# A change to a kernel

A Trainium2 kernel in raw Bass. Each change is traced through the code before it is run; then its result is given, and at the end why.

## The inputs

From the reference program:

~~~python
kernel_name = 'mk_flamingo_gated_d1_seqx_r2_ac3e38'
~~~

The reference program's inputs, by name, type and shape:

~~~text
x: float32 [2, 2048, 512]
ctx_768: float32 [2, 77, 384]
mask_BxS2_bf1: bool [2, 77]
g_xattn: float32 [1]
g_ffn: float32 [1]
L0_xattn_Wq: float32 [512, 512]
L0_xattn_Wk: float32 [384, 512]
L0_xattn_Wv: float32 [384, 512]
L0_xattn_Wo: float32 [512, 512]
L0_ffn_clip_x: float32 [1]
L0_ffn_clip_down: float32 [1]
L0_ffn_w_gate: float32 [1408, 512]
L0_ffn_w_up: float32 [1408, 512]
L0_ffn_w_down: float32 [512, 1408]
~~~

## The kernel

This version passes the check below. Parts that the changes do not touch are left out, as marked.

~~~python
from contextlib import ExitStack
import concourse.bass as bass
from concourse import mybir
F32 = mybir.dt.float32
F32R = mybir.dt.float32r
BF16 = mybir.dt.bfloat16
I8 = mybir.dt.int8
I32 = mybir.dt.int32
U8 = mybir.dt.uint8
ACT = mybir.ActivationFunctionType
ALU = mybir.AluOpType
X = mybir.AxisListType.X
RMAX = bass.bass_isa.ReduceOp.max
P = 128
B = 2
S = 2048
D = 512
KD = D // P
C = 384
KC = C // P
M = 77
H = 16
HD = D // H
HG = P // HD
NT = B * S // P
I = 1408
KI = I // P
HH = H // 2
HW = HH * M
GW = HG * M
KB = -(-HW // P)
VW = HD + 1
# ... lines 33 to 35 left out
NG = B * S // G
NS = 4
EPS = 1e-5
QMAX = 127.0
SCALE = HD ** -0.5
def heads_of(k):
    return P * k // M, (min(P * k + P, HW) - 1) // M
SLOT0 = [sum(heads_of(j)[1] - heads_of(j)[0] + 1 for j in range(k)) for k in range(KB + 1)]
ROWS = [min(P, HW - P * k) for k in range(KB)]
CHUNKS = [(0, 4), (4, 8), (8, 2 * KB)]
def flamingo_block(nc, x, ctx_in, mask, g_xattn, g_ffn, Wq, Wk, Wv, Wo, clip_x, clip_down,
                   w_gate, w_up, w_down, out):
    x_v = x.rearrange("b (t p) d -> p (b t) d", p=P)
# ... lines 49 to 51 left out
    with top:
        def tensors(stack):
            def sb(name, shape, dt=F32):
                return stack.enter_context(nc.sbuf_tensor("sb_" + name, shape, dt))
            def pb(name, shape, dt=F32):
                return stack.enter_context(nc.psum_tensor("ps_" + name, shape, dt))
            def sem(name):
                return stack.enter_context(nc.semaphore(name))
            return sb, pb, sem
        sb, _, sem = tensors(top)
        x1 = sb("x1", [P, NT, D])
        wgu = sb("wgu", [P, 2, KD, I], BF16)
        identf = sb("identf", [P, P])
        identb = sb("identb", [P, P], BF16)
        rs2 = sb("rs2", [P, NT])
        nb2 = sb("nb2", [P, NT])
        xmax = sb("xmax", [P, NT])
        swgu = sb("swgu", [P, 2 * KI])
        swd = sb("swd", [P, KD])
        mhalf = sb("mhalf", [P, 1])
# ... lines 72 to 78 stand in the diff
        with attn:
            sb, _, sem = tensors(attn)
            wq_hi = sb("wq_hi", [P, KD, D], F32R)
            wq_lo = sb("wq_lo", [P, KD, D], F32R)
            xT_hi = [sb(f"xT_hi{i}", [P, KD, 2 * P], F32R) for i in range(2)]
            xT_lo = [sb(f"xT_lo{i}", [P, KD, 2 * P], F32R) for i in range(2)]
# ... lines 85 to 88 left out
            k_hi = sb("k_hi", [P, B, KD, GW], F32R)
            k_lo = sb("k_lo", [P, B, KD, GW], F32R)
            vblk = sb("vblk", [P, B, 2, SLOT0[KB], VW])
            work = ExitStack()
            with work:
                sb, pb, sem = tensors(work)
                sg_e = sb("sg_e", [P, 2])
# ... lines 96 to 123 left out
                p_p = [pb(f"p{i}", [P, 4, P]) for i in range(2)]
                p_ob = pb("o", [P, 512])
                p_o = p_ob[:, 0:HH * VW].rearrange("p (h d) -> p h d", h=HH)
                p_y = pb("y", [P, D])
                LATE = NT - 2 * (KC + KD)
                wk_raw = x1[:, LATE:LATE + KC, :]
                wv_raw = x1[:, LATE + KC:LATE + 2 * KC, :]
                wq_raw = x1[:, LATE + 2 * KC:LATE + 2 * KC + KD, :]
                wo_raw = x1[:, LATE + 2 * KC + KD:NT, :]
                c_sb = prob[0][0:M, :, :].rearrange("p a n -> p (a n)")[:, 0:B * C]\
                    .rearrange("p (b c) -> p b c", b=B)
                cTs = prob[1][:, :, :].rearrange("p a n -> p (a n)")
# ... lines 136 to 160 stand in the diff
                l_wq = sem("l_wq")
                l_wo = sem("l_wo")
                l_v = sem("l_v")
                l_x = [sem(f"l_x{i}") for i in range(6)]
# ... lines 165 to 175 stand in the diff
                v_klo = sem("v_klo")
                v_wq = sem("v_wq")
                v_wo = sem("v_wo")
                a_tg = sem("a_tg")
                a_khi = sem("a_khi")
                a_wq = sem("a_wq")
# ... lines 182 to 192 left out
                v_zero = sem("v_zero")
# ... lines 194 to 240 left out
                def row(n):
                    return x1[:, span(n), :].rearrange("p a d -> p (a d)")
# ... lines 243 to 251 left out
                @block.sync
                def _(sp):
                    def weights(k):
                        return k.rearrange("(k p) n -> p k n", p=P)
                    def rows(w):
                        if w:
# ... lines 258 to 273 stand in the diff
                            r0, r1 = max(P * k, M * h), min(P * k + P, M * h + M, HW)
                            sp.dma_start(vblk[r0 - P * k:r1 - P * k, :, :, SLOT0[k] + h - head0, :],
                                         v_sb[r0 - M * h:r1 - M * h, :, h:H:HH, :]).then_inc(l_v, 16)
                    rows(1)
                    sp.dma_start(wo_raw, weights(Wo)).then_inc(l_wo, 16)
                    sp.dma_start(x1[:, 8:12, :], x_v[:, 8:12, :]).then_inc(l_x[3], 16)
                    for w in range(2, NW):
                        rows(w)
                @block.gpsimd
                def _(pool):
                    def deviation(n, t):
                        mv, rs, nb = mv1[t % 2], rs1[t % 2], nb1[t % 2]
                        wait(pool, v_st, n + 1)
                        wait(pool, g_nb, n)
                        wait(pool, a_xn, n - 1)
                        pool.tensor_tensor(ve[:, :], mv[:, 1:2], eps[:, :], ALU.add).then_inc(g_self, 1)
                        pool.tensor_tensor(nmean[:, :], mv[:, 0:1], minus[:, :], ALU.mult).then_inc(g_self, 1)
                        wait(pool, g_self, 3 * n + 2)
                        pool.tensor_tensor(rs[:, :], ve[:, :], mhalf[:, :], ALU.pow).then_inc(g_self, 1)
                        wait(pool, g_self, 3 * n + 3)
                        pool.tensor_tensor(nb[:, :], nmean[:, :], rs[:, :], ALU.mult).then_inc(g_nb, 1)
                    def deviation2(m):
                        wait(pool, v_st2, m + 1)
                        wait(pool, g_nb2, m)
                        pool.tensor_tensor(ve2[:, :], mvt[:, 1:2], eps[:, :], ALU.add).then_inc(g_self2, 1)
                        pool.tensor_tensor(nmean2[:, :], mvt[:, 0:1], minus[:, :], ALU.mult).then_inc(g_self2, 1)
# ... lines 300 to 302 left out
                        pool.tensor_tensor(nb2[:, span(m)], nmean2[:, :], rs2[:, span(m)], ALU.mult)\
                            .then_inc(g_nb2, 1)
                    def slot(n, t):
                        if runs(n + 5, NT):
                            deviation(n + 5, t + 5)
                        if runs(n - 3, NT):
                            deviation2(n - 3)
                        if runs(n, NW):
                            wait(pool, v_wam, n + 1)
                            wait(pool, v_wi8, n + 1)
                            wait(pool, t_wT, n)
                            pool.tensor_tensor(swgu[:, span(n)], w_am[:, :], step[:, :], ALU.mult).then_inc(g_sc, 1)
                            pool.tensor_copy(w_bf[:, :], w_i8[:, :]).then_inc(g_wbf, 1)
                    pool.memset(identf[:, :], 0.0).then_inc(g_zero, 1)
# ... lines 317 to 332 stand in the diff
                def _(act):
                    def normalise(n, t):
                        wait(act, g_nb, n + 1)
                        wait(act, t_x, n)
                        act.activation(xn[:, :], x1[:, span(n), :].rearrange("p a d -> p (a d)"), ACT.Identity,
                                       bias=nb1[t % 2][:, :], scale=rs1[t % 2][:, :]).then_inc(a_xn, 1)
                    def x_part(n, t):
                        wait(act, t_x, n + 1)
                        wait(act, t_q, n - t % 2 - 2)
                        act.copy(xT_hi[t // 2][:, :, t % 2 * P:(t % 2 + 1) * P], p_x[:, :, :]).then_inc(a_xhi, 1)
                    def q_part(m, t):
                        wait(act, t_q, m + 1)
                        wait(act, t_s, 2 * (m - t % 2) - 4)
                        act.copy(q_hi[t // 2][:, t % 2 * 2:t % 2 * 2 + 2, :], p_q[:, :, :]).then_inc(a_qhi, 1)
                    def slot(n, t):
                        if runs(n - 2, NT):
# ... lines 349 to 351 left out
                            act.copy(oT(n - 2)[0], p_x[:, :, :]).then_inc(a_ohi, 1)
                        if isinstance(n, int) and n == 1:
                            act.wait_ge(l_v, 16 * SLOT0[KB])
                        for c, (k0, k1) in enumerate(CHUNKS):
                            if c == 2 and runs(n - 4, NT):
                                wait(act, g_nb2, n - 3)
                                wait(act, v_xmax, n - 3)
                                act.activation(xabs[:, :], row(n - 4), ACT.Abs, bias=nb2[:, span(n - 4)],
                                               scale=rs2[:, span(n - 4)]).then_inc(a_abs, 1)
                            if runs(n - 1, NT):
                                wait(act, t_p, 3 * (n - 1) + c + 1)
                                wait(act, t_o, 2 * (n - 1) - (c == 0))
                                act.copy(pT[:, k0:k1, :], p_p[c % 2][:, 0:k1 - k0, :]).then_inc(a_p, 1)
                        if runs(n - 1, NW):
                            wait(act, t_wT, n)
                            w = n - 1
                            act.copy(wgu[:, span(w // KI), :, span(w % KI * P, P)]
                                     .rearrange("p a k i -> p (a k) i"),
                                     p_x[:, :, 0:P // 2].bitcast(BF16)).then_inc(a_wT, 1)
                        for half in range(2):
                            if runs(n, NT):
                                wait(act, v_sub, 2 * n + half + 1)
                                act.activation(prob[t % 2][:, half, :], prob[t % 2][:, half, :], ACT.Exp,
                                               scale=SCALE).then_inc(a_exp, 1)
                            if half == 0 and runs(n + 2, NT):
                                q_part(n + 2, (t + 2) % 4)
                        if runs(n + 4, NT):
                            x_part(n + 4, t)
                        if runs(n + 5, NT):
                            normalise(n + 5, t + 5)
                        if isinstance(n, int) and n == 1:
# ... lines 383 to 423 stand in the diff
                @block.vector
                def _(dve):
                    def stats(n):
                        dve.bn_stats(bn1[:, :], x1[:, span(n), :].rearrange("p a d -> p (a d)")).then_inc(v_bn, 1)
                    def stats_end(n, t):
                        dve.bn_aggr(mv1[t % 2][:, :], bn1[:, :]).then_inc(v_st, 1)
                    def stats_both(n):
                        wait(dve, v_st, n)
                        stats(n)
                        wait(dve, v_bn, n + 1)
                        wait(dve, g_nb, n - 1)
                        stats_end(n, n)
                    def x_part(n, t):
                        wait(dve, a_xhi, n + 1)
                        wait(dve, t_q, n - t % 2 - 2)
                        cols = slice(t % 2 * P, (t % 2 + 1) * P)
                        dve.tensor_tensor(xT_lo[t // 2][:, :, cols], p_x[:, :, :],
                                          xT_hi[t // 2][:, :, cols].bitcast(F32), ALU.subtract).then_inc(v_xlo, 1)
                    def q_part(m, t):
                        wait(dve, a_qhi, m + 1)
                        wait(dve, t_s, 2 * (m - t % 2) - 4)
                        chunks = slice(t % 2 * 2, t % 2 * 2 + 2)
                        dve.tensor_tensor(q_lo[t // 2][:, chunks, :], p_q[:, :, :],
                                          q_hi[t // 2][:, chunks, :].bitcast(F32), ALU.subtract).then_inc(v_qlo, 1)
                    def half_scores():
                        return p_s[:, :, 0:GW].rearrange("p g (h m) -> p g h m", h=HG)
                    def scores_max(n, half):
                        wait(dve, t_s, 2 * n + half + 1)
                        wait(dve, v_sub, 2 * n + half)
                        dve.tensor_reduce(smax[:, half, :].rearrange("p (g h) -> p g h", g=2), half_scores(), X,
                                          ALU.max).then_inc(v_max, 1)
                    def scores_sub(n, t, half):
                        wait(dve, v_max, 2 * n + half + 1)
                        wait(dve, t_p, 3 * (n - 1))
                        dve.tensor_tensor(
                            prob[t % 2][:, half, :].rearrange("p (g h m) -> p g h m", g=2, h=HG), half_scores(),
                            smax[:, half, :].rearrange("p (g h) -> p g h", g=2).unsqueeze(3)
                            .broadcast_to([P, 2, HG, M]), ALU.subtract).then_inc(v_sub, 1)
                    def outputs_rec(n, half):
                        wait(dve, t_o, 2 * n + half + 1)
                        wait(dve, v_o, 2 * n + half)
                        dve.reciprocal(rden[:, half, :], p_o[:, :, HD]).then_inc(v_rec, 1)
                    def outputs_norm(n, half):
                        wait(dve, v_rec, 2 * n + half + 1)
                        wait(dve, t_oT, n)
                        dve.tensor_tensor(o_sb[:, half * HH * HD:(half + 1) * HH * HD]
                                          .rearrange("p (h d) -> p h d", h=HH), p_o[:, :, 0:HD],
                                          rden[:, half, :].unsqueeze(2).broadcast_to([P, HH, HD]), ALU.mult)\
                           .then_inc(v_o, 1)
                    def out_part(m):
# ... lines 474 to 477 left out
                        dve.tensor_tensor(o_lo, p_x[:, :, :], o_hi.bitcast(F32), ALU.subtract).then_inc(v_olo, 1)
                    def slot(n, t):
# ... lines 480 to 484 left out
                        if runs(m, NT):
                            wait(dve, t_y, m + 1)
                            dve.tensor_tensor(row(m), y_bank(m), row(m), ALU.add).then_inc(v_x1, 1)
# ... lines 488 to 491 left out
                        if isinstance(n, int) and n == 0:
                            stats_both(5)
                            dve.tensor_scalar(sg_1[:, :], sg_e[:, :], 1.0, None, ALU.add).then_inc(v_sig, 1)
# ... lines 495 to 503 left out
                        if runs(n, NW):
                            wait(dve, d_w, 16 * n + 16)
                            wait(dve, g_sc, n)
                            dve.tensor_reduce(w_am[:, :], w_in[:, :], X, ALU.max, apply_absolute_value=True)\
# ... lines 508 to 520 left out
                        if runs(n, NW):
                            wait(dve, v_winv, n + 1)
                            wait(dve, g_wbf, n)
                            dve.tensor_scalar(w_i8[:, :], w_in[:, :], w_inv[:, :], QMAX, ALU.mult, ALU.mult)\
# ... lines 525 to 527 left out
                        if isinstance(n, int) and n == 2:
                            dve.wait_ge(a_wo, 1)
                            dve.tensor_tensor(wo_lo[:, :, :], wo_raw, wo_hi[:, :, :].bitcast(F32),
                                              ALU.subtract).then_inc(v_wo, 1)
                        if runs(n - 4, NT):
                            wait(dve, a_abs, n - 3)
                            dve.tensor_reduce(xmax[:, span(n - 4)], xabs[:, :], X, ALU.max).then_inc(v_xmax, 1)
                        if runs(n + 2, NT):
                            q_part(n + 2, (t + 2) % 4)
                        if runs(n + 6, NT):
                            wait(dve, v_st, n + 6)
                            if isinstance(n, int) and n + 6 == 8:
                                dve.wait_ge(l_x[3], 16)
                            if isinstance(n, int) and n + 6 == 9:
                                dve.wait_ge(l_x[4], 16)
                            if isinstance(n, int) and n + 6 == NT - KD:
                                dve.wait_ge(l_x[5], 16)
# ... lines 545 to 548 left out
                        if runs(n - 1, NT):
                            outputs_norm(n - 1, 1)
                        if runs(n + 6, NT):
                            wait(dve, v_bn, n + 7)
                            wait(dve, g_nb, n + 5)
                        if runs(n + 4, NT):
# ... lines 555 to 634 stand in the diff
                    def three(o, hi, lo, rhi, rlo, first, last):
                        pe.matmul(o, hi, rhi, start=first, stop=False)
                        pe.matmul(o, hi, rlo, start=False, stop=False)
                        return pe.matmul(o, lo, rhi, start=False, stop=last)
                    def x_transpose(n):
                        wait(pe, a_xn, n + 1)
                        wait(pe, v_xlo, n)
                        for k in range(KD):
                            last = pe.transpose(p_x[:, k, :], xn[:, k * P:(k + 1) * P], identf[:, :])
                        last.then_inc(t_x, 1)
                    def queries(m, t, part):
                        if part == 0:
                            wait(pe, v_xlo, m - t % 2 + 2)
                            wait(pe, v_qlo, m)
                        g = t % 2 * 2 + part
                        cols = slice(g * P, (g + 1) * P)
                        xh, xl = xT_hi[t // 2], xT_lo[t // 2]
                        for k in range(KD):
                            last = three(p_q[:, part, :], wq_hi[:, k, cols], wq_lo[:, k, cols],
                                         xh[:, k, :], xl[:, k, :], k == 0, k == KD - 1)
                        if part:
                            last.then_inc(t_q, 1)
                    def scores(n, t, half):
# ... lines 658 to 660 left out
                        rows = slice(t % 2 * P, (t % 2 + 1) * P)
                        for i in range(2):
                            g = 2 * half + i
                            qh, ql = q_hi[t // 2][:, g, rows], q_lo[t // 2][:, g, rows]
# ... lines 665 to 667 left out
                            pe.matmul(s, qh, keys(k_hi), start=True, stop=False)
                            pe.matmul(s, qh, keys(k_lo), start=False, stop=False)
                            last = pe.matmul(s, ql, keys(k_hi), start=False, stop=True)
                        last.then_inc(t_s, 1)
                    def prob_transpose(n, t, c):
                        wait(pe, a_exp, 2 * n + (1 if c == 0 else 2))
                        wait(pe, a_p, 3 * n + (0, -1, 1)[c])
                        if isinstance(n, int) and n == 0:
                            pe.wait_ge(v_zero, 1)
                        k0, k1 = CHUNKS[c]
                        for k in range(k0, k1):
                            half, j = divmod(k, KB)
                            last = pe.transpose(p_p[c % 2][0:ROWS[j], k - k0, :],
                                                prob[t % 2][:, half, P * j:P * j + ROWS[j]], identf[:, :])
                        last.then_inc(t_p, 1)
                    def outputs(n, half):
# ... lines 684 to 686 left out
                        for j in range(KB):
                            first, end = heads_of(j)
                            rows = slice(0, ROWS[j])
# ... lines 690 to 696 left out
                    def keep_warm(times):
                        for _ in range(times):
                            last = pe.matmul(p_q[:, 0, 0:P], identf[:, :], identf[:, :], start=True, stop=True)
                        last.then_inc(t_warm, 1)
# ... lines 701 to 721 left out
                    def slot(n, t):
# ... lines 723 to 729 left out
                        if runs(n + 2, NT):
                            queries(n + 2, (t + 2) % 4, 0)
                        ending = isinstance(n, int) and NT - 2 <= n <= NT
                        if ending:
                            keep_warm(4)
# ... lines 735 to 750 left out
                        if runs(n + 2, NT):
                            queries(n + 2, (t + 2) % 4, 1)
                        if ending:
                            keep_warm(3)
                        if runs(n - 1, NT):
                            outputs(n - 1, 1)
                        if runs(n + 4, NT):
                            wait(pe, v_olo, n - 1)
                            wait(pe, a_wT, n if not isinstance(n, int) else min(n, NW))
                            x_transpose(n + 4)
                        if isinstance(n, int) and n == NT:
                            keep_warm(4)
# ... lines 763 to 799 stand in the diff
            sb, _, sem = tensors(ffn)
            wdT = sb("wdT", [P, KI, D], BF16)
            h = sb("h", [P, NS * TG, KI, P])
            hmax = sb("hmax", [P, NG * KI])
            h_out = [sem(f"h_out{i}") for i in range(NS)]
            up = ExitStack()
            with up:
# ... lines 807 to 869 left out
                def _(sp):
                    for r in range(KD):
                        sp.dma_start(wd_raw[:, r, :], w_down[r * P:(r + 1) * P, :]).then_inc(l_wd[r], 16)
                    for g in range(NG - NS):
                        sp.wait_ge(v_h, KI * (g + 1))
# ... lines 875 to 877 left out
                    for g in range(NG - NS):
                        sp.wait_ge(h_out[g], 16)
# ... lines 880 to 888 left out
                def _(act):
                    def quantise(n, t):
                        wait(act, c_xqb, n - 1)
                        act.activation(xq8[t % 2][:, :], x1[:, span(n), :].rearrange("p a d -> p (a d)"), ACT.Identity,
                                       bias=nbq[:, span(n)], scale=rsq[:, span(n)]).then_inc(a_xq8, 1)
                    def place(n, j, t):
                        wait(act, t_t, n + 1)
                        act.copy(xqT[j][:, :, t * P:(t + 1) * P], p_t[t % 2][:, 0:KD, :]).then_inc(c_xqT, 1)
                    def down_part(u):
                        c = wd_chunk(u - 1)
                        if c is not None:
# ... lines 900 to 903 left out
                            act.copy(wd_bf[c % 2][:, 0:n], wd_i8[c % 2][:, 0:n]).then_inc(a_wdb, 1)
# ... lines 905 to 911 left out
                    def group(g, j, slot):
                        for i in range(KI):
# ... lines 914 to 916 left out
                            act.activation(silu[(j * KI + i) % 2][:, :, :].rearrange("p t n -> p (t n)"), p_g[(j * KI + i) % 2][:, :], ACT.Silu,
                                           scale=sgu[:, i:i + 1]).then_inc(a_silu, 1)
# ... lines 919 to 928 left out
                    act.activation(warm[:, :], eps[:, :], ACT.Silu).then_inc(a_warm, 1)
# ... lines 930 to 935 left out
                def _(dve):
                    dve.tensor_reduce(am1[:, :], xmax[:, :], X, ALU.max).then_inc(v_am, 1)
# ... lines 938 to 943 left out
                    dve.tensor_scalar(rsq[:, :], rs2[:, :], sxi[:, :], None, ALU.mult).then_inc(v_sx, 1)
                    dve.tensor_scalar(nbq[:, :], nb2[:, :], sxi[:, :], None, ALU.mult).then_inc(v_sx, 1)
                    dve.tensor_scalar(sgu[:, :], swgu[:, :], sx[:, :], None, ALU.mult).then_inc(v_sx, 1)
                    dve.wait_ge(v_sx, 5)
                    def down_part(u):
# ... lines 949 to 957 left out
                        if k == 1:
                            dve.wait_ge(v_wd, steps)
                            dve.tensor_reduce(wd_max[:, r:r + 1], wd_am[:, r, :], X, ALU.max).then_inc(v_wd, 1)
# ... lines 961 to 964 left out
                        if k >= 2:
                            c, cols = wd_chunk(u), wd_cols(k - 2)
# ... lines 967 to 969 left out
                            dve.tensor_scalar(wd_i8[c % 2][:, 0:cols.stop - cols.start], wd_raw[:, r, cols],
                                              wd_inv[:, r:r + 1], QMAX, ALU.mult, ALU.mult).then_inc(v_wd8, 1)
                    def group(g, j, slot):
# ... lines 973 to 976 left out
                        for i in range(KI):
# ... lines 978 to 981 left out
                            dve.scalar_tensor_tensor(steps_h, p_u[(j * KI + i) % 2][:, :, :],
                                                     sgu[:, KI + i:KI + i + 1], silu[(j * KI + i) % 2][:, :, :],
                                                     ALU.mult, ALU.mult).then_inc(v_h, 1)
# ... lines 985 to 1002 left out
                def _(pe):
# ... lines 1004 to 1009 left out
                    def group(g, j, slot):
                        wait(pe, c_xqT, g * TG + TG)
                        for i in range(KI):
                            u = g * KI + i
                            for what, banks, free, done in ((0, p_g, a_silu, t_g), (1, p_u, v_h, t_u)):
# ... lines 1015 to 1019 left out
                                last.then_inc(done, 1)
# ... lines 1021 to 1038 left out
            with down:
# ... lines 1040 to 1043 left out
                spare, spare_up = [wgu[:, i, :, :].rearrange("p k i -> p (k i)").bitcast(F32) for i in range(2)]
# ... lines 1045 to 1071 left out
                def _(sp):
                    with sp.Fori(0, 2) as r:
                        for k in range(RT):
                            v = r * RT + k
                            sp.wait_ge(g_out, v + 1)
                            sp.dma_start(out_v[:, span((v + RT) % NT), :].rearrange("p a d -> p (a d)"),
                                         yd[k % NY]).then_inc(o_out[k % NY], 16)
                    for i in range(NY):
                        sp.wait_ge(o_out[i], 16 * (2 * RT // NY))
                @block.gpsimd
                def _(pool):
# ... lines 1083 to 1085 left out
                    def add(v, k):
                        pool.wait_ge(v_yd, v + KD + 1)
                        pool.tensor_tensor(yd[k], yd[k], x1[:, span((v + RT) % NT), :].rearrange("p a d -> p (a d)"),
                                           ALU.add).then_inc(g_out, 1)
# ... lines 1090 to 1095 left out
                def _(act):
                    for v in range(2 * RT):
# ... lines 1098 to 1100 left out
                        act.copy(hq[v % 4][:, :, :], h8[v % 2][:, :, :]).then_inc(a_hq, 1)
# ... lines 1102 to 1105 left out
                def _(dve):
                    dve.tensor_reduce(hm1[:, :], hmax[:, :], X, ALU.max).then_inc(v_hm, 1)
# ... lines 1108 to 1116 left out
                    def quantise(v, k):
                        wait(dve, a_hq, v - 1)
                        dve.tensor_scalar(h8[k % 2][:, :, :], h[:, k, :, :], shi[:, :], None,
                                          ALU.mult).then_inc(v_h8, 1)
# ... lines 1121 to 1127 left out
                    dve.tensor_scalar(dscale[:, :], p_d[:, :, :].rearrange("p k n -> p (k n)"), sh[:, :],
                                      tg[:, 1:2], ALU.mult, ALU.mult).then_inc(v_sh, 1)
# ... lines 1130 to 1140 left out
                    dve.tensor_tensor(yd[NY - 1], yd[NY - 1], x1[:, RT - 1, :], ALU.add).then_inc(g_out, 1)
                @block.tensor
                def _(pe):
                    def keep_warm(times):
                        for _ in range(times):
                            last = pe.matmul(p_z[3][:, :], wdT[:, 0, 0:P], wdT[:, 0, :], start=True, stop=True)
                        last.then_inc(t_warm, 1)
# ... lines 1148 to 1182 left out
~~~

## The check

Each version is built for the chip and then run in the instruction-level simulator with its race detector on. The run must end, and the outputs must be finite and agree with the reference within bounds. A version can fail by a data race, a semaphore race, a deadlock, NaN or inf, wrong values, a read of memory that it has not written, or a refusal by the build. The simulator fills memory that was never written with NaN and refuses most reads of bytes that still belong to an earlier tile. The race detector takes semaphore waits and drains, with what follows from them, as order. Queue order serves between TensorE's matmuls and transposes, except in the row-tile case below; on another engine it does not order a compute instruction's write after an earlier compute instruction's read, whatever the distance. It also counts as data races, when nothing orders them, two engines on one PSUM bank and 32-partition quadrant, reads included; two matmuls from different row tiles of one tiling mode into one bank and quadrant; and two Pool instructions in which different Q7 cores both read or both write the same 16 partitions, the cores being counted from each operand's start partition. A wait on an engine's compute instruction covers its earlier compute instructions. Most reads of SBUF or PSUM bytes last written under another tensor's name are refused, padding included.

## Change 1, to the kernel above

~~~diff
--- before.py
+++ after.py
@@ -72,7 +72,6 @@
         eps = sb("eps", [P, 1])
         minus = sb("minus", [P, 1])
         step = sb("step", [P, 1])
-        gates = sb("gates", [P, 4])
         tg = sb("tg", [P, 2])
         sig = sb("sig", [P, 2])
         attn = ExitStack()
@@ -136,25 +135,33 @@
                 cT = cTs[:, 0:KC * B * M].rearrange("p (k b m) -> p k b m", k=KC, b=B)
                 cK = cTs[:, KC * B * M:2 * KC * B * M].rearrange("p (k b m) -> p k b m", k=KC, b=B)
                 spare = wgu[:, 1, :, :].rearrange("p k i -> p (k i)").bitcast(F32)
-                pick = spare[:, 5 * B * M:(5 + KC) * B * M].rearrange("p (k b m) -> p k b m", k=KC, b=B)
-                ramp_i, ramp, keep, drop, first = [
+                ramp_i, ramp, rampk, drop, pickw = [
                     spare[:, i * B * M:(i + 1) * B * M].rearrange("p (b m) -> p b m", b=B) for i in range(5)]
                 ramp_i = ramp_i.bitcast(I32)
-                small = spare[:, 8 * B * M:]
+                kc_hi, kc_lo = [spare[:, (5 + 4 * i) * B * M:(9 + 4 * i) * B * M].bitcast(F32R)
+                                .rearrange("p (b g m) -> p b g m", b=B, g=KD) for i in range(2)]
+                small = spare[:, 13 * B * M:]
                 rank, none = small[:, 0:B], small[:, B:2 * B]
-                keepT = small[0:M, 2 * B:3 * B]
-                c_0 = small[:, 3 * B:(3 + KC) * B].rearrange("p (k b) -> p k b", k=KC)
-                mask_u = small[:, P:2 * P].bitcast(U8)[:, 0:B * M].rearrange("p (b m) -> p b m", b=B)
-                maskT_u = small[0:M, 2 * P:3 * P].bitcast(U8)[:, 0:B]
+                keepT, firstT, rankT, kept = [small[0:M, (2 + i) * B:(3 + i) * B] for i in range(4)]
+                rampT_i, rampT = small[:, 6 * B:6 * B + 1].bitcast(I32), small[:, 6 * B + 1:6 * B + 2]
+                gate_row = small[0:1, 8 * B:8 * B + 4]
+                ones_row = small[0:1, P:2 * P]
+                mask_row = small[0:1, 2 * P:2 * P + B * M]
+                mask_u = small[0:1, 4 * P:5 * P].bitcast(U8)[:, 0:B * M]
                 v_sb = pT[0:M, :, :].rearrange("p a n -> p (a n)")[:, 0:B * H * VW]\
                     .rearrange("p (b h d) -> p b h d", b=B, h=H)
                 p_c = p_y[:, 0:KC * B * M].rearrange("p (k b m) -> p k b m", k=KC, b=B)
+                p_ck = p_p[0][:, :, :].rearrange("p k n -> p (k n)")[:, 0:KC * B * M]\
+                    .rearrange("p (k b m) -> p k b m", k=KC, b=B)
+                p_m = p_ob[:, 0:B * M].rearrange("p (b m) -> p b m", b=B)
+                p_mT = p_ob[0:M, 2 * P:2 * P + B]
+                p_gate = p_ob[:, 3 * P:3 * P + 4]
                 p_k = p_s[:, :, :].rearrange("p i (g n) -> p i g n", g=2)
                 p_v = [a[:, :, :].rearrange("p k n -> p (k n)") for a in p_p]
                 t_warm = sem("t_warm")
                 l_small = sem("l_small")
                 l_mask = sem("l_mask")
-                l_maskT = sem("l_maskT")
+                l_k = sem("l_k")
                 l_ctx = sem("l_ctx")
                 l_wk = sem("l_wk")
                 l_wv = sem("l_wv")
@@ -165,11 +172,18 @@
                 g_zero = sem("g_zero")
                 g_id = sem("g_id")
                 idb = sem("idb")
+                g_ramp = sem("g_ramp")
+                t_m = sem("t_m")
+                t_gate = sem("t_gate")
                 t_c = sem("t_c")
+                t_ck = sem("t_ck")
+                v_row = sem("v_row")
+                v_pick = sem("v_pick")
+                a_dummy = sem("a_dummy")
+                a_c = sem("a_c")
                 t_k = sem("t_k")
                 t_v = sem("t_v")
                 v_mask = sem("v_mask")
-                v_c = sem("v_c")
                 v_ck = sem("v_ck")
                 v_sig = sem("v_sig")
                 v_v = sem("v_v")
@@ -258,16 +272,22 @@
                             sp.wait_ge(v_wi8, w)
                         src = (w_gate if w < KI else w_up)[w % KI * P:(w % KI + 1) * P, :]
                         sp.dma_start(w_in[:, :], src).then_inc(d_w, 16)
+                    sp.dma_start(x1[:, 0:2, :], x_v[:, 0:2, :]).then_inc(l_x[0], 16)
                     sp.dma_start(c_sb, ctx_in.rearrange("b m c -> m b c")).then_inc(l_ctx, 16)
-                    sp.dma_start(x1[:, 0:2, :], x_v[:, 0:2, :]).then_inc(l_x[0], 16)
                     sp.dma_start(wk_raw, weights(Wk)).then_inc(l_wk, 16)
                     sp.dma_start(wq_raw, weights(Wq)).then_inc(l_wq, 16)
                     sp.dma_start(x1[:, 2:4, :], x_v[:, 2:4, :]).then_inc(l_x[1], 16)
                     sp.dma_start(wv_raw, weights(Wv)).then_inc(l_wv, 16)
                     sp.dma_start(x1[:, 4:8, :], x_v[:, 4:8, :]).then_inc(l_x[2], 16)
                     rows(0)
+                    sp.wait_ge(g_zero, 8)
+                    for kc, k_blk, done in ((kc_hi, k_hi, a_khi), (kc_lo, k_lo, v_klo)):
+                        sp.wait_ge(done, 1)
+                        for j in range(HG):
+                            rows_j = slice(HD * j, HD * j + HD)
+                            sp.dma_start(k_blk[rows_j, :, :, M * j:M * j + M].bitcast(F32).rearrange("p b g m -> p (b g) m"),
+                                         kc[rows_j, :, :, :].bitcast(F32).rearrange("p b g m -> p (b g) m")).then_inc(l_k, 16)
                     sp.wait_ge(v_v, 2 * B)
-                    sp.wait_ge(g_zero, 9)
                     for k in range(KB):
                         head0, head1 = heads_of(k)
                         for h in range(head0, head1 + 1):
@@ -317,16 +337,23 @@
                     pool.wait_ge(g_zero, 1)
                     pool.affine_select(out=identf[:, :], in_=identf[:, :], compare_op=ALU.not_equal, fill=1.0,
                                        base=0, pattern=[[-1, P]], channel_multiplier=1).then_inc(g_id, 1)
-                    pool.iota(ramp_i[:, :, :], [[0, B], [-1, M]], M, 0).then_inc(g_zero, 1)
+                    pool.memset(ones_row, 1.0).then_inc(g_ramp, 1)
+                    pool.memset(eps[:, :], EPS).then_inc(g_zero, 1)
+                    pool.iota(ramp_i[:, :, :], [[0, B], [-1, M]], M, 0).then_inc(g_ramp, 1)
+                    pool.iota(rampT_i, [[0, 1]], M, -1).then_inc(g_ramp, 1)
                     pool.memset(mhalf[:, :], -0.5).then_inc(g_zero, 1)
-                    pool.memset(eps[:, :], EPS).then_inc(g_zero, 1)
                     pool.memset(minus[:, :], -1.0).then_inc(g_zero, 1)
                     pool.memset(step[:, :], 1.0 / QMAX).then_inc(g_zero, 1)
+                    pool.wait_ge(g_ramp, 3)
+                    pool.tensor_copy(ramp[:, :, :], ramp_i[:, :, :]).then_inc(g_ramp, 1)
+                    pool.tensor_copy(rampT, rampT_i).then_inc(g_ramp, 1)
                     pool.memset(k_hi[:, :, :, :].bitcast(F32), 0.0).then_inc(g_zero, 1)
+                    pool.wait_ge(g_zero, 6)
+                    for n in range(2):
+                        deviation(n, n)
                     pool.memset(k_lo[:, :, :, :].bitcast(F32), 0.0).then_inc(g_zero, 1)
                     pool.memset(vblk[:, :, :, :, :], 0.0).then_inc(g_zero, 1)
-                    pool.wait_ge(g_zero, 9)
-                    for n in range(5):
+                    for n in range(2, 5):
                         deviation(n, n)
                     tile_slots(pool, slot)
                 @block.scalar
@@ -383,41 +410,38 @@
                             act.wait_ge(l_wo, 16)
                             act.copy(wo_hi[:, :, :], wo_raw).then_inc(a_wo, 1)
                             act.wait_ge(t_v, B)
-                            act.wait_ge(v_wq, 1)
+                            act.wait_ge(v_wq, KD)
                             act.dma_start(x1[:, 12:NT - KD, :], x_v[:, 12:NT - KD, :]).then_inc(l_x[4], 16)
                         if isinstance(n, int) and n == 2:
                             act.wait_ge(v_wo, 1)
                             act.dma_start(x1[:, NT - KD:NT, :], x_v[:, NT - KD:NT, :]).then_inc(l_x[5], 16)
-                    def bcast(a):
-                        return a.rearrange("(a n) -> a n", a=1).broadcast_to([P, 1])
-                    act.dma_start(mask_u[:, :, :], mask.rearrange("(a b) m -> a b m", a=1)
-                                  .broadcast_to([P, B, M])).then_inc(l_mask, 16)
-                    for b in range(B):
-                        act.dma_start(maskT_u[:, b:b + 1], mask[b:b + 1, :].rearrange("b m -> m b"))\
-                           .then_inc(l_maskT, 16)
+                    act.dma_start(mask_u, mask.rearrange("(a b) m -> a (b m)", a=1)).then_inc(l_mask, 16)
                     for i, a in enumerate((g_xattn, g_ffn, clip_x, clip_down)):
-                        act.dma_start(gates[:, i:i + 1], bcast(a)).then_inc(l_small, 16)
+                        act.dma_start(gate_row[:, i:i + 1], a.rearrange("(a n) -> a n", a=1)).then_inc(l_small, 16)
+                    act.wait_ge(g_zero, 2)
+                    act.activation(sg_e[:, 0:1], eps[:, :], ACT.Exp).then_inc(a_dummy, 1)
+                    act.wait_ge(t_c, 1)
+                    act.copy(cT, p_c).then_inc(a_c, 1)
                     normalise(0, 0)
                     x_part(0, 0)
                     normalise(1, 1)
+                    x_part(1, 1)
                     act.wait_ge(l_wq, 16)
-                    act.copy(wq_hi[:, :, :], wq_raw).then_inc(a_wq, 1)
-                    x_part(1, 1)
-                    act.wait_ge(l_small, 64)
-                    act.activation(tg[:, :], gates[:, 0:2], ACT.Tanh).then_inc(a_tg, 1)
-                    act.activation(sg_e[:, :], gates[:, 2:4], ACT.Exp, scale=-1.0).then_inc(a_tg, 1)
+                    for g in range(KD):
+                        cols = slice(g * P, (g + 1) * P)
+                        act.copy(wq_hi[:, :, cols], wq_raw[:, :, cols]).then_inc(a_wq, 1)
                     act.wait_ge(t_k, 2)
-                    act.wait_ge(g_zero, 7)
-                    for j in range(HG):
-                        for i in range(2):
-                            act.copy(k_hi[HD * j:HD * j + HD, :, 2 * i:2 * i + 2, M * j:M * j + M],
-                                     p_k[HD * j:HD * j + HD, i, :, 0:B * M]
-                                     .rearrange("p g (b m) -> p b g m", b=B)).then_inc(a_khi, 1)
+                    act.copy(kc_hi.rearrange("p b (i g) m -> p i g b m", i=2),
+                             p_k[:, :, :, 0:B * M].rearrange("p i g (b m) -> p i g b m", b=B)).then_inc(a_khi, 1)
+                    act.wait_ge(t_gate, 1)
+                    act.wait_ge(a_dummy, 1)
+                    act.activation(tg[:, :], p_gate[:, 0:2], ACT.Tanh).then_inc(a_tg, 1)
+                    act.activation(sg_e[:, :], p_gate[:, 2:4], ACT.Exp, scale=-1.0).then_inc(a_tg, 1)
                     q_part(0, 0)
                     normalise(2, 2)
-                    q_part(1, 1)
                     x_part(2, 2)
                     normalise(3, 3)
+                    q_part(1, 1)
                     x_part(3, 3)
                     normalise(4, 4)
                     tile_slots(act, slot)
@@ -555,80 +579,69 @@
                             x_part(n + 4, t)
                         if runs(n + 6, NT):
                             stats_end(n + 6, t)
-                    def self_done(k):
-                        dve.wait_ge(v_mask, k)
-                    def by_chunk(a):
-                        return a[:, :, :].unsqueeze(1).broadcast_to([P, KC, B, M])
                     dve.sem_inc(v_xmax, 1)
                     dve.wait_ge(g_id, 1)
                     dve.tensor_copy(identb[:, :], identf[:, :]).then_inc(idb, 1)
-                    dve.wait_ge(t_c, 1)
-                    dve.tensor_copy(cT, p_c).then_inc(v_c, 1)
                     dve.wait_ge(l_mask, 16)
-                    dve.wait_ge(g_zero, 2)
-                    dve.tensor_copy(keep[:, :, :], mask_u[:, :, :]).then_inc(v_mask, 1)
-                    dve.tensor_copy(ramp[:, :, :], ramp_i[:, :, :]).then_inc(v_mask, 1)
-                    self_done(2)
-                    dve.tensor_tensor(ramp[:, :, :], ramp[:, :, :], keep[:, :, :], ALU.mult).then_inc(v_mask, 1)
-                    dve.tensor_scalar(drop[:, :, :], keep[:, :, :], -1.0, 1.0, ALU.mult, ALU.add).then_inc(v_mask, 1)
-                    self_done(3)
-                    dve.tensor_reduce(rank[:, :], ramp[:, :, :], X, ALU.max).then_inc(v_mask, 1)
-                    dve.wait_ge(v_c, 1)
-                    dve.tensor_tensor(cK, cT, by_chunk(keep), ALU.mult).then_inc(v_mask, 1)
-                    self_done(5)
-                    dve.tensor_tensor(first[:, :, :], ramp[:, :, :], rank[:, :].unsqueeze(2).broadcast_to([P, B, M]),
-                                      ALU.is_equal).then_inc(v_mask, 1)
-                    dve.tensor_scalar(none[:, :], rank[:, :], 0.0, None, ALU.is_equal).then_inc(v_mask, 1)
-                    self_done(7)
-                    dve.tensor_tensor(first[:, :, :], first[:, :, :], keep[:, :, :], ALU.mult).then_inc(v_mask, 1)
-                    self_done(9)
-                    dve.tensor_tensor(pick, cT, by_chunk(first), ALU.mult).then_inc(v_mask, 1)
-                    self_done(10)
-                    dve.tensor_reduce(c_0[:, :, :], pick, X, ALU.add).then_inc(v_mask, 1)
-                    self_done(11)
-                    dve.tensor_tensor(pick, c_0[:, :, :].unsqueeze(3).broadcast_to([P, KC, B, M]), by_chunk(drop),
-                                      ALU.mult).then_inc(v_mask, 1)
-                    self_done(12)
-                    dve.tensor_tensor(cK, cK, pick, ALU.add).then_inc(v_ck, 1)
+                    dve.tensor_copy(mask_row, mask_u).then_inc(v_row, 1)
+                    dve.wait_ge(g_ramp, 5)
+                    dve.wait_ge(t_m, 1)
+                    dve.tensor_tensor(rampk[:, :, :], p_m, ramp[:, :, :], ALU.mult).then_inc(v_mask, 1)
+                    dve.tensor_copy(kept[:, :], p_mT).then_inc(v_mask, 1)
+                    dve.tensor_scalar(drop[:, :, :], p_m, -1.0, 1.0, ALU.mult, ALU.add).then_inc(v_mask, 1)
+                    dve.wait_ge(v_mask, 1)
+                    dve.tensor_reduce(rank[:, :], rampk[:, :, :], X, ALU.max).then_inc(v_mask, 1)
                     dve.wait_ge(l_x[0], 16)
                     for n in range(2):
                         stats_both(n)
-                    dve.wait_ge(l_maskT, 16 * B)
-                    dve.tensor_copy(keepT[:, :], maskT_u[:, :]).then_inc(v_mask, 1)
-                    self_done(13)
-                    dve.tensor_tensor(keepT[:, :], keepT[:, :], none[0:M, :], ALU.add).then_inc(v_mask, 1)
+                    dve.wait_ge(v_mask, 4)
+                    dve.tensor_scalar(rankT[:, :], kept[:, :], rampT[0:M, :], None, ALU.mult).then_inc(v_mask, 1)
+                    dve.tensor_scalar(none[:, :], rank[:, :], 0.0, None, ALU.is_equal).then_inc(v_mask, 1)
+                    for b in range(B):
+                        dve.tensor_scalar(pickw[0:M, b, :], identf[0:M, 0:M], kept[:, b:b + 1], None, ALU.mult)\
+                           .then_inc(v_mask, 1)
+                    dve.wait_ge(v_mask, 6)
+                    dve.tensor_tensor(firstT[:, :], rankT[:, :], rank[0:M, :], ALU.is_equal).then_inc(v_mask, 1)
+                    dve.tensor_tensor(keepT[:, :], kept[:, :], none[0:M, :], ALU.add).then_inc(v_mask, 1)
+                    dve.wait_ge(v_mask, 9)
+                    dve.tensor_tensor(firstT[:, :], firstT[:, :], kept[:, :], ALU.mult).then_inc(v_mask, 1)
+                    dve.wait_ge(v_mask, 11)
+                    for b in range(B):
+                        dve.scalar_tensor_tensor(pickw[0:M, b, :], drop[0:M, b, :], firstT[:, b:b + 1],
+                                                 pickw[0:M, b, :], ALU.mult, ALU.add).then_inc(v_pick, 1)
+                    dve.wait_ge(t_ck, 1)
+                    dve.tensor_copy(cK, p_ck).then_inc(v_ck, 1)
                     x_part(0, 0)
-                    dve.wait_ge(a_wq, 1)
-                    dve.tensor_tensor(wq_lo[:, :, :], wq_raw, wq_hi[:, :, :].bitcast(F32),
-                                      ALU.subtract).then_inc(v_wq, 1)
                     x_part(1, 1)
-                    dve.wait_ge(g_zero, 8)
-                    for j in range(HG):
-                        for i in range(2):
-                            rows, cols = slice(HD * j, HD * j + HD), slice(M * j, M * j + M)
-                            dve.wait_ge(a_khi, 2 * j + i + 1)
-                            dve.tensor_tensor(k_lo[rows, :, 2 * i:2 * i + 2, cols],
-                                              p_k[rows, i, :, 0:B * M].rearrange("p g (b m) -> p b g m", b=B),
-                                              k_hi[rows, :, 2 * i:2 * i + 2, cols].bitcast(F32),
-                                              ALU.subtract).then_inc(v_klo, 1)
+                    for g in range(KD):
+                        cols = slice(g * P, (g + 1) * P)
+                        dve.wait_ge(a_wq, g + 1)
+                        dve.tensor_tensor(wq_lo[:, :, cols], wq_raw[:, :, cols], wq_hi[:, :, cols].bitcast(F32),
+                                          ALU.subtract).then_inc(v_wq, 1)
+                    dve.wait_ge(a_khi, 1)
+                    dve.tensor_tensor(kc_lo.rearrange("p b (i g) m -> p i g b m", i=2),
+                                      p_k[:, :, :, 0:B * M].rearrange("p i g (b m) -> p i g b m", b=B),
+                                      kc_hi.bitcast(F32).rearrange("p b (i g) m -> p i g b m", i=2),
+                                      ALU.subtract).then_inc(v_klo, 1)
                     dve.wait_ge(l_x[1], 16)
                     stats_both(2)
                     q_part(0, 0)
-                    dve.wait_ge(a_tg, 2)
-                    self_done(14)
-                    for b in range(B):
+                    stats_both(3)
+                    x_part(2, 2)
+                    def values(b):
                         dve.wait_ge(t_v, b + 1)
                         dve.tensor_scalar(v_sb[:, b, :, 0:HD], p_v[b][0:M, :].rearrange("p (h d) -> p h d", h=H),
                                           tg[0:M, 0:1], keepT[:, b:b + 1], ALU.mult, ALU.mult).then_inc(v_v, 1)
                         dve.tensor_copy(v_sb[:, b, :, HD], keepT[:, b:b + 1].broadcast_to([M, H])).then_inc(v_v, 1)
-                    dve.wait_ge(v_v, 2 * B)
-                    dve.memset(p_p[1][:, 0, :], 0.0).then_inc(v_zero, 1)
-                    stats_both(3)
+                    dve.wait_ge(a_tg, 2)
+                    values(0)
                     q_part(1, 1)
-                    x_part(2, 2)
                     dve.wait_ge(l_x[2], 16)
                     stats_both(4)
                     x_part(3, 3)
+                    values(1)
+                    dve.wait_ge(v_v, 2 * B)
+                    dve.memset(p_p[1][:, 0, :], 0.0).then_inc(v_zero, 1)
                     tile_slots(dve, slot)
                 @block.tensor
                 def _(pe):
@@ -763,37 +776,64 @@
                             out_transpose(n - 1)
                         if runs(n - 2, NT):
                             project(n - 2)
-                    pe.wait_ge(g_id, 1)
-                    pe.wait_ge(l_ctx, 16)
-                    for k in range(KC):
-                        for b in range(B):
-                            last = pe.transpose(p_c[:, k, b, :], c_sb[:, b, k * P:(k + 1) * P], identf[0:M, 0:M])
-                    last.then_inc(t_c, 1)
-                    keep_warm(24)
-                    pe.wait_ge(v_ck, 1)
-                    pe.wait_ge(l_wk, 16)
-                    for g in range(KD):
+                    def keys_part(g):
                         for k in range(KC):
                             last = pe.matmul(p_k[:, g // 2, g % 2, 0:B * M], wk_raw[:, k, g * P:(g + 1) * P],
                                              cK[:, k, :, :].rearrange("p b m -> p (b m)"),
                                              start=(k == 0), stop=(k == KC - 1))
                         if g % 2:
                             last.then_inc(t_k, 1)
-                    x_transpose(0)
-                    x_transpose(1)
-                    pe.wait_ge(l_wv, 16)
-                    for b in range(B):
+                    def values_part(b):
                         for k in range(KC):
                             last = pe.matmul(p_v[b][0:M, :], cT[:, k, b, :], wv_raw[:, k, :],
                                              start=(k == 0), stop=(k == KC - 1))
                         last.then_inc(t_v, 1)
-                    pe.wait_ge(v_wq, 1)
-                    for m in range(2):
-                        queries(m, m, 0)
-                        queries(m, m, 1)
+                    pe.wait_ge(g_id, 1)
+                    keep_warm(4)
+                    pe.wait_ge(g_ramp, 1)
+                    pe.wait_ge(v_row, 1)
+                    pe.matmul(p_m.rearrange("p b m -> p (b m)"), ones_row, mask_row, start=True, stop=True)
+                    for b in range(B):
+                        last = pe.matmul(p_mT[:, b:b + 1], mask_row[:, b * M:(b + 1) * M], ones_row[:, 0:1],
+                                         start=True, stop=True)
+                    last.then_inc(t_m, 1)
+                    keep_warm(6)
+                    pe.wait_ge(l_ctx, 16)
+                    for k in range(KC):
+                        for b in range(B):
+                            last = pe.transpose(p_c[:, k, b, :], c_sb[:, b, k * P:(k + 1) * P], identf[0:M, 0:M])
+                    last.then_inc(t_c, 1)
+                    pe.wait_ge(l_small, 64)
+                    pe.wait_ge(v_mask, 3)
+                    pe.matmul(p_gate, ones_row, gate_row, start=True, stop=True).then_inc(t_gate, 1)
+                    keep_warm(4)
+                    x_transpose(0)
+                    pe.wait_ge(v_pick, B)
+                    for k in range(KC):
+                        for b in range(B):
+                            last = pe.matmul(p_ck[:, k, b, :], c_sb[:, b, k * P:(k + 1) * P], pickw[0:M, b, :],
+                                             start=True, stop=True)
+                    last.then_inc(t_ck, 1)
+                    pe.wait_ge(v_ck, 1)
+                    pe.wait_ge(l_wk, 16)
+                    keys_part(0)
+                    keys_part(1)
+                    x_transpose(1)
+                    keys_part(2)
+                    keys_part(3)
+                    for part in range(2):
+                        pe.wait_ge(v_wq, part + 1)
+                        queries(0, 0, part)
                     x_transpose(2)
+                    pe.wait_ge(a_c, 1)
+                    pe.wait_ge(l_wv, 16)
+                    values_part(0)
+                    for part in range(2):
+                        pe.wait_ge(v_wq, part + 3)
+                        queries(1, 1, part)
                     x_transpose(3)
-                    pe.wait_ge(v_klo, 2 * HG)
+                    values_part(1)
+                    pe.wait_ge(l_k, 16 * 2 * HG)
                     tile_slots(pe, slot)
         ffn = ExitStack()
         with ffn:
~~~

### Trace

1. The hunks, in order.
- `gates` [P,4] is dropped.
- `spare` is recut: `rampk`, `pickw`, `kc_hi`, `kc_lo`, `small` and its pieces. New PSUM views are `p_ck` (on `p_p[0]`) and `p_m`, `p_mT`, `p_gate` (on `p_ob`). `l_maskT` becomes `l_k`.
- Semaphores `g_ramp, t_m, t_gate, t_ck, v_row, v_pick, a_dummy, a_c` are added and `v_c` is dropped.
- SP: the x load moves first, and eight DMAs go from `kc` into `k_hi`/`k_lo`.
- Pool: ones, two iotas and two copies on `g_ramp`; `g_zero` falls to eight; two deviations move earlier.
- ACT: row loads of mask and gates, a dummy Exp, the `cT` copy, `wq_hi` in four parts, one `kc_hi` copy.
- DVE: mask arithmetic through `p_m`/`p_mT`, `pickw`, the `cK` copy, one `kc_lo`, `values(b)` split.
- PE: broadcasts by matmul, `p_ck` by matmul, and interleaved keys, queries and values.

2. Do the views overlap? B*M = 154, and one half of `wgu` is 4*1408 bf16 = 2816 fp32. Five ramps end at 770, `kc_hi` at 1386, `kc_lo` at 2002; each `kc` holds 2*4*77 = 616. `small` has 814 columns: pieces at 0–13, gates 16–19, ones 128–255, mask_row 256–409, mask_u 512–639. They are disjoint and in range. In `prob[1]`, cT and cK end at 924 of the 1232 that two halves of HW = 616 give. `p_ck` uses 462 of 512.

3. Pool counts. `g_zero`: identf 1, eps 2, mhalf 3, minus 4, step 5, k_hi 6, k_lo 7, vblk 8. `pool.wait_ge(g_zero, 6)` covers the constants of `deviation`; SP's wait for 8 is the total; ACT's wait for 2 covers eps. `g_ramp`: ones 1, iotas 2 and 3, then `wait_ge(g_ramp, 3)`, copies 4 and 5. PE needs only 1 for `ones_row`; DVE waits for 5. The iota to copy hazard is thus closed by a semaphore, and all operands start at partition 0.

4. Bank `p_ob`. PE writes `p_m` and `p_mT`, with `t_m` on the last. DVE reads as v_mask 1 (`rampk`), 2 (`kept`), 3 (`drop`). Could the gate matmul collide with those reads? It follows `pe.wait_ge(v_mask, 3)`, so no. Each of these matmuls is a complete group with start=True, so clearing bits harms no open sum; the Trainium skill's PSUM page says first_mm clears bits, not data. ACT reads `p_gate` after t_gate. The first write of `p_o` follows `a_tg`, v_v and the later prob chain.

5. DVE mask counts. `rank` is 4 after a wait for 1. After 4: rankT 5, none 6, pickw 7 and 8. After 6: firstT 9, keepT 10. After 9: firstT in place 11. After 11 the two scalar_tensor_tensor instructions read pickw (7, 8), drop and firstT. Every self-read and in-place rewrite has its wait.

6. Is the arithmetic the same? `pickw[m,m']` = ident*kept[m] + (1-keep[m'])*firstT[m]; then c_sb.T @ pickw gives c[m'] where kept and c[first] where dropped. `ramp` falls from 77 to 1 along m. `rampT` has base M and channel multiplier -1, the same 77 - m. An all-masked row gives firstT = 0, hence cK = 0, and keepT = 0 + none = 1, as before.

7. Gates. Four DMAs fill `gate_row` on partition 0; `l_small` 64 is their total. The ones matmul spreads them over 128 partitions. `sg_e[:,0:1]` is written by the dummy, and `act.wait_ge(a_dummy, 1)` precedes the real write.

8. Keys. `p_k` is complete at t_k 2. ACT makes kc_hi (a_khi 1), DVE then kc_lo (v_klo 1), so the two readers never share the banks. Element map: kc[p,b,2i+g,m] from p_k[p,i,g,b*77+m], the old mapping. SP copies for j = 0, 1, 3 rows 32j..32j+31 to columns 77j. Eight DMAs give 128 = `16 * 2 * HG`. The memsets precede them by g_zero 8, and PE enters `scores` after l_k, hence after both reads of `p_s`.

9. Are the kc operands legal? The view "p i g b m" names four free dimensions, on a tensor_tensor that the Trainium skill lists with three 3-D patterns. In kc, g steps 77 and i steps 154, so (i g) is one run of four with step 77; with b and m that is three. In p_k, b and m are contiguous, so they join into one run of 154, leaving i, g and that run: at most three dimensions. Each operand is expressible in three; whether the builder joins them is not printed, and the declaration of `p_s` is left out. This stays a small risk.

10. Deadlock, start of the prologue. DVE row copy → PE t_m → DVE masks → stats 0, 1 → Pool deviations → ACT `normalise(0)` after t_c. PE's gate needs v_mask 3, which precedes stats. `x_transpose(0)` needs a_xn 1. v_pick needs no PE work after t_m. Then t_ck, v_ck and keys 0, 1; `x_transpose(1)` needs v_xlo 1, which DVE gives right after the cK copy, and a_xn 2. Keys 2, 3 follow, while ACT does `x_part(1,1)` and wq. It closes.

11. Middle and end. `queries(0,0,part)` waits v_xlo 2 and v_wq 1, 2. `x_transpose(2)` needs a_xn 3, from g_nb 3, from stats 2 after v_klo, after t_k 2 already issued; ACT's `q_part(0,0)` before it needs t_q 1, issued. values_part(0) needs a_c. `queries(1)` needs v_qlo 1 and v_wq 4. DVE stats 3 needs g_nb 2; `x_part(2,2)` needs a_xhi 3 from t_x 3. values(0) needs t_v 1; `q_part(1,1)` needs t_q 2. `x_transpose(3)` needs a_xn 4 and v_xlo 3; then values 1, t_v 2, v_v 4. No cycle appears.

12. Reused memory. `p_p[0]` goes from p_ck to p_v[0]: PE passed v_ck first. p_v[1] is read before the memset, by v_v 4. The DMA into x1[12:28] waits t_v 2 and `v_wq` KD = 4, so the raw weights are finished with. cT's bank `p_y` is read before a_c, which PE awaits. spare's second half of wgu is rewritten only from w = 11, far later.

13. Forecast: no certain fault stands. The riskiest new access is the shared `p_ob` bank, closed by `pe.wait_ge(v_mask, 3)`; the residual doubt is the four named dimensions of step 9. A pass is expected.

Verdict before the run: it passes the check (chance of passing: 83 in 100).

### Result

The version passed the check. It also gave the right result on a Trainium2 chip.

## Why change 1 passed

A near version failed with a data race:

~~~text
PsumBankConflict: PSUM bank conflict (core 0): PE WRITE(ps_o) and the earlier DVE READ(ps_o) both use PSUM bank 6, partitions 0-31, and nothing orders them: the earlier instruction is DVE instruction #5 and engine PE is only synchronized with DVE instructions through #2.
Prior Instruction I-1494 : DVE TensorScalarPtr out=[dt.float32@sb_wgu_set+3278:[[5632, 128], [1, 154]]] in=[dt.float32@ps_o_set:[[512, 128], [1, 154]], -1, 1] op0=AluOpType.mult reverse0=False op1=AluOpType.add reverse1=False apply_transpose=False is_tensor_scalar_addr=False is_scalar_tensor_tensor=False is_tensor_tensor_scan=False negate_second_output=False  update:S[v_mask]++1
[cut]
~~~

From that version to this one:

~~~diff
--- before.py
+++ after.py
@@ -805,4 +805,5 @@
                     last.then_inc(t_c, 1)
                     pe.wait_ge(l_small, 64)
+                    pe.wait_ge(v_mask, 3)
                     pe.matmul(p_gate, ones_row, gate_row, start=True, stop=True).then_inc(t_gate, 1)
                     keep_warm(4)
~~~

The easiest place to break is the bank behind `p_ob`. `p_m` (columns 0–153), `p_mT` (256–257) and `p_gate` (384–387) all lie in it, and three engines use it: PE writes it, DVE reads the mask parts, and ACT reads `p_gate` after `t_gate`. DVE reads it for `rampk`, `kept` and `drop` (`v_mask` 1, 2, 3) while PE is free to run on. `pe.wait_ge(v_mask, 3)` before the gate matmul holds PE until the third read is done. After `t_m`, the other PE waits up to there, `l_ctx` and `l_small`, concern DMAs only and order no DVE read.

The near version lacks only that line. Its message names DVE instruction #5, whose constants -1 and 1 and 154 columns are those of `drop`, with PE synchronized only through #2. Counting `identb`, `mask_row`, `rampk`, `kept`, `drop`, #2 is the copy that increments `v_row`. The PE instruction is cut from the message, but the code leaves only the `p_gate` matmul: `p_m` and `p_mT` come before the `t_m` that `drop` waits for, and before any write of `p_o` PE passes `pe.wait_ge(v_pick, B)`, which is later than #5. Disjoint columns do not help.

The deciding rule is in the stated check and in the Trainium skill's PSUM page: two engines on one bank and 32-partition quadrant must be ordered, reads included. On the chip the skill reports `PSUM_COLLISION` for overlapping accesses; the near version on a chip is not run.

The trace in hindsight. The forecast was right. Step 4 decided it: it asked whether the gate matmul could meet the DVE reads and closed that with `pe.wait_ge(v_mask, 3)`, the line the near version lacks. One detail is wrong: step 8 lists j = 0, 1, 3, but `for j in range(HG)` with HG = 4 runs j = 0 to 3, as its own count of eight DMAs needs. Recounted: `g_zero` ends at 8, `v_mask` at 11, `l_k` at 8 × 16 = 128, and `small` has 2816 − 2002 = 814 columns. Step 9 left a doubt about the operands with four named free dimensions; the build accepted them and the chip result was right, which settles it. Step 9 also leaned on the unprinted declaration of `p_s`, and step 4's remark on the first write of `p_o` partly on left-out lines of `outputs`.

To carry over. When a change packs several small matmul outputs into one PSUM bank, check that each later matmul into that bank waits for every other engine's earlier read there, even at different columns.
